# A change to a kernel

A Trainium2 kernel in raw Bass. Each change is traced through the code before it is run; then its result is given, and at the end why.

## The inputs

From the reference program:

~~~python
kernel_name = 'mk_seq_postln_d1_jaxref_r8_f0b19b'
~~~

The reference program's inputs, by name, type and shape:

~~~text
L0_attn_u: float32 [16, 256, 256]
L0_attn_W_in: float32 [256, 1288]
L0_attn_conv_w: float32 [4, 768]
L0_attn_conv_b: float32 [768]
L0_attn_dt_bias: float32 [8]
L0_attn_A_log: float32 [8]
L0_attn_D: float32 [8]
L0_attn_norm_scale: float32 [512]
L0_attn_W_out: float32 [512, 256]
L0_ffn_gate_W_packed: int32 [2048, 128]
L0_ffn_gate_scales: float32 [2048, 8]
L0_ffn_up_W_packed: int32 [2048, 128]
L0_ffn_up_scales: float32 [2048, 8]
L0_ffn_down_W_packed: int32 [256, 1024]
L0_ffn_down_scales: float32 [256, 64]
~~~

## The kernel

This version passes the check below. Parts that the changes do not touch are left out, as marked.

~~~python
from contextlib import ExitStack
import concourse.bass as bass
from concourse import mybir
ALU = mybir.AluOpType
ACT = mybir.ActivationFunctionType
F32 = mybir.dt.float32
F32R = mybir.dt.float32r
I32 = mybir.dt.int32
U16 = mybir.dt.uint16
BF16 = mybir.dt.bfloat16
P = 128
EPS = 1e-5
QUARTER_BITS = 124 << 7
USES = (["uT0", "uT1", "dt", "x4", "x5", "x0", "x1", "x2", "x3", "z0", "z1", "z2", "z3", "CB0", "XT0",
         "D0a", "D0b", "Y0", "XT1", "D1a", "D1b", "Y1", "Yoff0", "CB1", "gT0", "XT2", "D2a", "D2b",
         "op0", "gT1", "Y2", "XT3", "D3a", "D3b", "op1", "gT2", "Y3", "Yoff1", "op2", "gT3", "op3"])
CONV_ORDER = (4, 5, 0, 1, 2, 3)
SLOTS = [["uT"], ["dt", "x4", "x5"], ["x0", "x1"], ["x2", "x3"], ["z0", "z1"], ["z2", "z3"],
         ["CB0", "R0", "XT0"], ["D0"], ["R1", "Y0", "XT1"], ["D1"], ["R2", "Y1", "CB1", "gT0", "XT2"], ["D2"],
         ["R3", "op0", "gT1", "Y2", "XT3"], ["D3"], ["op1", "gT2", "Y3"], ["op2", "gT3"], ["op3", "ln1"]]
def stages(rest, slots=len(SLOTS)):
    order, at = [], 0
    for n, slot in enumerate(SLOTS):
        order += [(name, None) for name in slot]
        upto = min((n + 1) * len(rest) // slots, len(rest))
        order += [(None, r) for r in rest[at:upto]]
        at = upto
    return order
class Signal:
    def __init__(self, sem, per, base=0, step=1):
        self.sem, self.per, self.base, self.step = sem, per, base, step
    def at(self, group, k):
        return group * (self.per * self.step) + (self.base + k) * self.step
def wait(eng, signal, group, k):
    value = signal.at(group, k)
    if not isinstance(value, int) or value > 0:
        eng.wait_ge(signal.sem, value)
def mamba_ffn_kernel(nc, u, W_in, conv_w, conv_b, dt_bias, A_log, D, norm_scale, W_out,
                     gate_p, gate_s, up_p, up_s, down_p, down_s, out):
    BATCH, SEQ, DM = u.shape
    DI = norm_scale.shape[0]
    H = D.shape[0]
    HP = DI // H
    NIN = W_in.shape[1]
    FF = gate_p.shape[0]
    TOK = 512
    NT = TOK // P
    GROUPS = BATCH * SEQ // TOK
    KT = DM // P
    JT = DI // P
    CT = (NIN - H - DI) // P
    NF = FF // P
    UNITS = 12
# ... lines 54 to 57 left out
    with ExitStack() as ctx:
        def sb(name, shape, dt=F32):
            return ctx.enter_context(nc.sbuf_tensor(name, shape, dt))
        def sig(name, per, base=0, step=1):
            return Signal(ctx.enter_context(nc.semaphore(name)), per, base, step)
# ... lines 63 to 71 left out
        chan = sb("chan", [P, 34])
        dtb, a_neg, d_bc = sb("dtb", [P, H]), sb("a_neg", [P, H]), sb("d_bc", [P, H])
        half, eps, inv_di = sb("minus_half", [P, NT]), sb("eps", [P, NT]), sb("inv_di", [P, 1])
        g_sc, u_sc = sb("g_sc", [P, NF * 8]), sb("u_sc", [P, NF * 8])
        d_sc = sb("d_sc", [P, 2, 64])
        u_sb = sb("u_sb", [P, NT, DM])
        uT_hi, uT_lo = sb("uT_hi", [P, KT, TOK], F32R), sb("uT_lo", [P, KT, TOK], F32R)
        R_hi = uT_hi[:, :, :].rearrange("p k (h l) -> p (k h) l", l=P)
        R_lo = uT_lo[:, :, :].rearrange("p k (h l) -> p (k h) l", l=P)
        xbc = sb("xbc", [P, CT, TOK])
        zs = sb("zs", [P, NT, DI])
# ... lines 83 to 91 left out
        ssq, ms, rms_v, rms = (sb(name, [P, NT]) for name in ("ssq", "mean_square", "rms_v", "rms"))
        gT_hi, gT_lo = sb("gT_hi", [P, DI], F32R), sb("gT_lo", [P, DI], F32R)
        bn6, mv = sb("bn6", [P, NT, 6]), sb("mv", [P, NT, 2])
        lnv, lnr = sb("lnv", [P, NT]), sb("lnr", [P, NT])
# ... lines 96 to 100 left out
        fbn6, fmv = sb("fbn6", [P, NT, 6]), sb("fmv", [P, NT, 2])
        flnv, flnr = sb("flnv", [P, NT]), sb("flnr", [P, NT])
# ... lines 103 to 110 left out
        MB = [ctx.enter_context(nc.psum_tensor(f"mixer{b}", [P, 512], F32)) for b in range(4)]
        GB = ctx.enter_context(nc.psum_tensor("gate_bank", [P, 512], F32))
        UB = ctx.enter_context(nc.psum_tensor("up_bank", [P, 512], F32))
        OB = [ctx.enter_context(nc.psum_tensor(f"down{b}", [P, 512], F32)) for b in range(2)]
# ... lines 115 to 120 left out
        crt = sig("consts_rounded", 0)
        a_exp = sig("a_exp", 0)
        win_ok, wout_ok = sig("win_split", 0), sig("wout_split", 0)
# ... lines 124 to 129 left out
        wt_lo = sig("weights_lo", 0)
        u_in = sig("u_in", 1, step=16)
        uT_h, uT_l = sig("uT_hi_done", 2), sig("uT_lo_done", 2)
        dt_abs, dt_exp, dt_step = sig("dt_abs", 1), sig("dt_exp", 1), sig("dt_step", 18)
        dA_ok = sig("dA_split", 1)
        conv0, conv = sig("conv_first_tap", 6), sig("conv_taps", 18)
        xbc_ok, zs_ok = sig("xbc_ready", 6), sig("zs_ready", 4)
        R_ok, dec_ok, W_ok = sig("R_ready", 4), sig("decay_ready", 8), sig("W_ready", 4)
        cb_act, cb_ok = sig("cb_scalar_part", 2), sig("cb_ready", 2)
        x_ok, xt_ok = sig("xdt_ready", 4), sig("xtail_ready", 2)
        y_step = sig("y_step", 16)
        ssq_ok, rms_step = sig("ssq_ready", 4), sig("rms_step", 12)
        gT_h, gT_l = sig("gT_hi_done", 4), sig("gT_lo_done", 4)
        r_ok, ln_bn, ln_mv, ln_pow, h_ok = (sig("residual", 4), sig("ln_stats", 4), sig("ln_mean_var", 4),
                                            sig("ln_pow", 2), sig("h_ready", 4))
        G_ready, U_ready = sig("gate_ready", 17, UNITS), sig("up_ready", 17, UNITS)
        hres_ok = sig("h_res_ready", 1, step=16)
        hT_h, hT_l = sig("hT_hi_done", 2), sig("hT_lo_done", 2)
        gelu_ok, inter_ok = sig("gelu_ready", 16), sig("inter_ready", 16)
        in_h, in_l, down_ok = sig("inter_hi", 16), sig("inter_lo", 16), sig("down_done", 16)
        o_sum, o_bn, o_mv, o_pow, o_ok = (sig("out_residual", 4), sig("out_stats", 4), sig("out_mean_var", 4),
                                          sig("out_pow", 2), sig("out_ready", 4))
        stored = sig("stored", 1, step=16)
        def bank(use):
            return MB[USES.index(use) % 4]
        def ready(use):
            n = USES.index(use)
            return bank_ready[n % 4], n // 4 + 1
        def wait_ready(eng, use, g):
            s, k = ready(use)
            wait(eng, s, g, k)
# ... lines 161 to 169 left out
        def wait_bank(eng, use, g):
            n = USES.index(use)
            if n >= 4:
                s, k = read_by[USES[n - 4]]
                wait(eng, s, g, k)
            else:
                s, k = read_by[USES[n::4][-1]]
                wait(eng, s, g - 1, k)
        def f32(ap):
            return ap.bitcast(F32)
        ffn_items = [("F1", 0)] + [("unit", n) for n in range(NF)] + [("down", NF - 1), ("final", 0)]
        prep_items = [("prep", n) for n in range(UNITS)]
        def prep_dst(n, a):
            kind, i = n // 4, n % 4
            if kind < 2:
                return [w[:, a, i * 512:(i + 1) * 512].rearrange("p (q m) -> p q m", q=4)
                        for w in ((wg_hi, wg_lo), (wu_hi, wu_lo))[kind]]
            t0 = 8 * (i % 2) + a
            return [w[:, t0:t0 + 7:2, (i // 2) * P:(i // 2 + 1) * P] for w in (wd_hi, wd_lo)]
        block = ctx.enter_context(nc.Block())
        @block.sync
        def _(sp):
            sp.dma_start(rows[0:24, :], conv_w.rearrange("i (c p) -> (i c) p", p=P)).then_inc(const_in.sem, 16)
            sp.dma_start(rows[24:30, :], conv_b.rearrange("(c p) -> c p", p=P)).then_inc(const_in.sem, 16)
            sp.dma_start(rows[30:34, :], norm_scale.rearrange("(c p) -> c p", p=P)).then_inc(const_in.sem, 16)
            sp.dma_start(dtb[:, :], dt_bias.partition_broadcast(P)).then_inc(const_in.sem, 16)
            sp.dma_start(a_neg[:, :], A_log.partition_broadcast(P)).then_inc(const_in.sem, 16)
            sp.dma_start(d_bc[:, :], D.partition_broadcast(P)).then_inc(const_in.sem, 16)
            sp.dma_start(u_sb[:, :, :], u_v[0]).then_inc(u_in.sem, 16)
            sp.dma_start(win_raw, W_in.rearrange("(k p) n -> p k n", p=P)).then_inc(win_in.sem, 16)
            for sc, src in ((g_sc, gate_s), (u_sc, up_s)):
                sp.dma_start(sc[:, :].rearrange("p (b c) -> p b c", b=NF // 2),
                             src.rearrange("(b p a) c -> p b (a c)", p=P, a=2)).then_inc(const_in.sem, 16)
            sp.dma_start(d_sc[:, :, :], down_s.rearrange("(t p) b -> p t b", p=P)).then_inc(const_in.sem, 16)
            def load_codes(n):
                if n >= 2:
                    wait(sp, cstep, 0, 8 * (n - 1))
                kind, i = n // 4, n % 4
                if kind < 2:
                    src = (gate_p, up_p)[kind].rearrange("(b p a) j -> p b (a j)", p=P, a=2)[:, 2 * i:2 * i + 2, :]
                    dst = raw[:, n % 2, :].rearrange("p (b j) -> p b j", b=2)
                else:
                    src = down_p.rearrange("(t p) j -> p t j", p=P)[:, i // 2, (i % 2) * 512:(i % 2) * 512 + 512]
                    dst = raw[:, n % 2, :]
                sp.dma_start(dst, src).then_inc(codes_in[n % 2].sem, 16)
            load_codes(0)
            load_codes(1)
            sp.dma_start(wout_raw, W_out.rearrange("(j p) d -> p j d", p=P)).then_inc(wout_in.sem, 16)
            for n in range(2, UNITS):
                load_codes(n)
            def wait_for(*rises):
                values = [s.at(g, k) for s, g, k in rises]
                values = [v if isinstance(v, int) else sp.to_reg(v) for v in values]
                sp.wait_ge(win_in.sem, 16)
                for (s, _, _), v in zip(rises, values):
                    sp.wait_ge(s.sem, v)
            def load_u(g):
                wait_for((r_ok, g - 1, 4))
                sp.dma_start(u_sb[:, :, :], u_v[g]).then_inc(u_in.sem, 16)
            def store(f):
                wait_for((o_ok, f, 4))
                sp.dma_start(out_v[f], h_res[:, :, :]).then_inc(stored.sem, 16)
            def keep_h(f):
                wait_for((h_ok, f, 4), *([(stored, f, 0)] if not isinstance(f, int) or f > 0 else []))
                sp.dma_start(h_res[:, :, :], h_sb[:, :, :]).then_inc(hres_ok.sem, 16)
            load_u(1)
            keep_h(0)
            with sp.Fori(1, GROUPS - 1) as g:
                load_u(g + 1)
                store(g - 1)
                keep_h(g)
            store(GROUPS - 2)
            keep_h(GROUPS - 1)
            store(GROUPS - 1)
            wait(sp, stored, GROUPS - 1, 1)
        @block.tensor
        def _(pe):
            def mm3(dst, left, right, first, last):
                (lh, ll), (rh, rl) = left, right
                nc.tensor.matmul(dst, lh, rh, start=first, stop=False, skip_group_check=True)
                nc.tensor.matmul(dst, lh, rl, start=False, stop=False, skip_group_check=True)
                return nc.tensor.matmul(dst, ll, rh, start=False, stop=last, skip_group_check=True)
            def mixer(name, g):
                kind, i = name.rstrip("0123456789"), name[-1]
                i = int(i) if i.isdigit() else 0
                if kind == "uT":
                    wait(pe, u_in, g, 1)
                    for k in range(KT):
# ... lines 258 to 346 left out
            def down(n, f):
                wait(pe, in_l, f, n + 1)
                for t in range(NT):
                    mm = mm3(OB[t // 2][:, (t % 2) * DM:(t % 2 + 1) * DM],
                             [x[:, n % 2, t * P:(t + 1) * P] for x in (in_hi, in_lo)],
                             [w[:, n, :] for w in (wd_hi, wd_lo)], n == 0 and t % 2 == 0, n == NF - 1)
                mm.then_inc(down_ok.sem, 1)
            def ffn(kind, n, f):
                if kind == "F1":
                    wait(pe, h_ok, f, 4)
                    for k, (b, done) in enumerate(((GB, G_ready), (UB, U_ready))):
                        for t in range(NT):
                            mm = nc.tensor.transpose(b[:, t * P:(t + 1) * P], h_sb[:, t, k::2], ident[:, :])
                        mm.then_inc(done.sem, 1)
                elif kind == "unit":
                    if n == 0:
                        wait(pe, hT_l, f, 2)
                    for wh, wl, b, done, read in ((wg_hi, wg_lo, GB, G_ready, gelu_ok),
                                                  (wu_hi, wu_lo, UB, U_ready, inter_ok)):
                        if n:
                            wait(pe, read, f, n)
                        for k in range(KT):
                            mm = mm3(b[:, :], [w[:, k, n * P:(n + 1) * P] for w in (wh, wl)],
                                     [x[:, k, :] for x in (hT_hi, hT_lo)], k == 0, k == KT - 1)
                        mm.then_inc(done.sem, 1)
                    if n:
                        down(n - 1, f)
                elif kind == "down":
                    down(n, f)
            def prep(n):
                wait(pe, deq, 0, 2 * n + 2)
                for a, (b, done) in enumerate(((GB, G_ready), (UB, U_ready))):
                    if n:
                        pe.wait_ge(wt_lo.sem, 2 * n - 1 + a)
                    for q in range(4):
                        mm = nc.tensor.transpose(b[:, q * P:(q + 1) * P], wdq[:, a, q * P:(q + 1) * P], ident[:, :])
                    mm.then_inc(done.sem, 1)
            pe.wait_ge(consts.sem, 5)
            pe.wait_ge(const_in.sem, 16 * 9)
            nc.tensor.transpose(MB[0][:, 0:34], rows, ident[0:34, 0:34]).then_inc(bank_ready[0].sem, 1)
            pe.wait_ge(crt.sem, 3)
            for name, item in stages(prep_items, 12):
                if name:
                    if name == "dt":
                        pe.wait_ge(win_ok.sem, 2)
                    if name == "CB0":
                        pe.wait_ge(crt.sem, 4)
                    if name == "op0":
                        pe.wait_ge(wout_ok.sem, 1)
                    if name[0] != "R":
                        mixer(name, 0)
                else:
                    prep(item[1])
            pe.wait_ge(wt_lo.sem, 2 * UNITS)
            with pe.Fori(1, GROUPS) as g:
                for name, item in stages(ffn_items):
                    if name:
                        if name[0] != "R":
                            mixer(name, g)
                    else:
                        ffn(*item, g - 1)
            for item in ffn_items:
                ffn(*item, GROUPS - 1)
        @block.scalar
        def _(act):
            def silu(n, g):
                c = CONV_ORDER[n]
                wait(act, conv, g, 3 * n + 3)
                nc.scalar.activation(xbc[:, c, :], xbc[:, c, :], ACT.Silu).then_inc(xbc_ok.sem, 1)
            def mixer(name, g):
                kind, i = name.rstrip("0123456789"), name[-1]
                i = int(i) if i.isdigit() else 0
                if kind == "uT":
                    wait_ready(act, "D3b", g - 1)
                    for k in range(KT):
                        wait_ready(act, f"uT{k}", g)
                        nc.scalar.activation(uT_hi[:, k, :], bank(f"uT{k}")[:, :], ACT.Copy).then_inc(uT_h.sem, 1)
                elif kind == "dt":
                    wait(act, dt_abs, g, 1)
                    nc.scalar.activation(dte[:, :], dta[:, :], ACT.Exp, scale=-1.0).then_inc(dt_exp.sem, 1)
                elif kind == "x":
                    n = CONV_ORDER.index(i)
                    wait_ready(act, f"x{i}", g)
                    wait_ready(act, "XT3", g - 1)
                    nc.scalar.activation(xbc[:, i, :], bank(f"x{i}")[:, :], ACT.Identity,
                                         bias=chan[:, 24 + i:25 + i],
                                         scale=chan[:, 18 + i:19 + i]).then_inc(conv0.sem, 1)
                    if n:
                        silu(n - 1, g)
                elif kind == "z":
                    if i == 0:
                        silu(CT - 1, g)
                    wait_ready(act, f"z{i}", g)
                    wait_ready(act, f"gT{i}", g - 1)
                    wait(act, ssq_ok, g - 1, i + 1)
                    nc.scalar.activation(zs[:, i, :], bank(f"z{i}")[:, :], ACT.Silu).then_inc(zs_ok.sem, 1)
                elif kind == "CB":
                    wait_ready(act, f"CB{i}", g)
                    if i:
                        wait_ready(act, "Yoff0", g)
                    else:
                        wait_ready(act, "Yoff1", g - 1)
                    nc.scalar.activation(cb[:, 1, :], bank(f"CB{i}")[:, P:2 * P], ACT.Copy)
                    nc.scalar.activation(e2[:, i, :], bank(f"CB{i}")[:, 3 * P:3 * P + H],
                                         ACT.Exp).then_inc(cb_act.sem, 1)
                elif kind == "D":
                    if i:
                        wait_ready(act, f"Y{i - 1}", g)
                    else:
                        wait_ready(act, "Y3", g - 1)
                    for n, use in enumerate((f"D{i}a", f"D{i}b")):
                        wait_ready(act, use, g)
                        nc.scalar.activation(dec[:, 4 * n:4 * n + 4, :],
                                             bank(use)[:, :].rearrange("p (h l) -> p h l", h=4),
                                             ACT.Exp).then_inc(dec_ok.sem, 1)
                elif kind == "gT":
                    wait(act, y_step, g, (3, 8, 11, 16)[i])
                    nc.scalar.activation(y[:, i % 2, :], zs[:, i, :], ACT.Square,
                                         accum_out=ssq[:, i:i + 1]).then_inc(ssq_ok.sem, 1)
                    wait_ready(act, f"gT{i}", g)
                    if i:
                        wait_ready(act, f"op{i - 1}", g)
                    else:
                        wait_ready(act, "op3", g - 1)
                    nc.scalar.activation(gT_hi[:, :], bank(f"gT{i}")[:, :], ACT.Copy).then_inc(gT_h.sem, 1)
            def inter_hi(n, f):
                wait(act, inter_ok, f, n + 1)
                if n >= 2:
                    wait(act, down_ok, f, n - 1)
                nc.scalar.activation(in_hi[:, n % 2, :], act_sb[:, n % 2, :], ACT.Copy).then_inc(in_h.sem, 1)
            def ffn(kind, n, f):
                if kind == "F1":
                    for k, (b, done) in enumerate(((GB, G_ready), (UB, U_ready))):
                        wait(act, done, f, 1)
                        nc.scalar.activation(hT_hi[:, k, :], b[:, :], ACT.Copy).then_inc(hT_h.sem, 1)
                elif kind == "unit":
                    if n:
                        inter_hi(n - 1, f)
                    wait(act, G_ready, f, n + 2)
                    if n >= 2:
                        wait(act, in_l, f, n - 1)
                    nc.scalar.activation(act_sb[:, n % 2, :], GB[:, :], ACT.Gelu_apprx_tanh).then_inc(gelu_ok.sem, 1)
                elif kind == "down":
                    inter_hi(n, f)
            def prep(n):
                for a, (b, done) in enumerate(((GB, G_ready), (UB, U_ready))):
                    act.wait_ge(done.sem, n + 1)
                    dst, _ = prep_dst(n, a)
                    nc.scalar.activation(dst, b[:, :].rearrange("p (q m) -> p q m", q=4),
                                         ACT.Copy).then_inc(wt_hi.sem, 1)
            act.wait_ge(const_in.sem, 16 * 9)
            nc.scalar.activation(a_neg[:, :], a_neg[:, :], ACT.Exp).then_inc(a_exp.sem, 1)
            act.wait_ge(win_in.sem, 16)
            for k in range(KT):
                nc.scalar.activation(win_hi[:, k, :], win_raw[:, k, :], ACT.Copy).then_inc(win_top.sem, 1)
            act.wait_ge(wsc.sem, 4)
            nc.scalar.activation(wout_hi[:, :, :], wout_raw, ACT.Copy).then_inc(wout_top.sem, 1)
            for name, item in stages(prep_items, 12):
                if name:
                    if name == "x4":
                        act.wait_ge(crt.sem, 4)
                        act.wait_ge(win_ok.sem, 2)
                    if name == "z0":
                        act.wait_ge(wout_ok.sem, 1)
                    mixer(name, 0)
                else:
                    prep(item[1])
            with act.Fori(1, GROUPS) as g:
                for name, item in stages(ffn_items):
                    if name:
                        mixer(name, g)
                    else:
                        ffn(*item, g - 1)
            for item in ffn_items:
                ffn(*item, GROUPS - 1)
        @block.vector
        def _(dve):
            tt, ts, stt = nc.vector.tensor_tensor, nc.vector.tensor_scalar, nc.vector.scalar_tensor_tensor
            def head(ap):
                return ap.rearrange("p (h c) -> p h c", h=H)
            def mixer(name, g):
                kind, i = name.rstrip("0123456789"), name[-1]
                i = int(i) if i.isdigit() else 0
                if kind == "uT":
                    for k in range(KT):
                        wait(dve, uT_h, g, k + 1)
# ... lines 533 to 536 left out
                    def link(ins):
                        n[0] += 1
                        ins.then_inc(dt_step.sem, 1)
                        wait(dve, dt_step, g, n[0])
# ... lines 541 to 570 left out
                                  ALU.mult, ALU.add)
                        ins.then_inc(conv.sem, 1)
                        wait(dve, conv, g, 3 * n + d)
                elif kind == "CB":
                    wait(dve, cb_act, g, i + 1)
                    tt(cb[:, 0, :], bank(f"CB{i}")[:, 0:P], tri[:, :], ALU.mult)
                    tt(cb[:, 2, :], bank(f"CB{i}")[:, 2 * P:3 * P], tri[:, :], ALU.mult).then_inc(cb_ok.sem, 1)
                elif kind == "XT":
                    use = f"XT{i}"
# ... lines 580 to 640 left out
            def inter_lo(n, f):
                wait(dve, in_h, f, n + 1)
                tt(in_lo[:, n % 2, :], act_sb[:, n % 2, :], f32(in_hi[:, n % 2, :]), ALU.subtract)\
                    .then_inc(in_l.sem, 1)
            def ffn(kind, n, f):
                if kind == "F1":
                    for k, b in enumerate((GB, UB)):
                        wait(dve, hT_h, f, k + 1)
                        tt(hT_lo[:, k, :], b[:, :], f32(hT_hi[:, k, :]), ALU.subtract).then_inc(hT_l.sem, 1)
                elif kind == "unit":
                    if n:
                        inter_lo(n - 1, f)
                    wait(dve, gelu_ok, f, n + 1)
                    wait(dve, U_ready, f, n + 2)
                    tt(act_sb[:, n % 2, :], UB[:, :], act_sb[:, n % 2, :], ALU.mult).then_inc(inter_ok.sem, 1)
                elif kind == "down":
                    inter_lo(n, f)
                elif kind == "final":
                    wait(dve, down_ok, f, NF)
                    wait(dve, hres_ok, f, 1)
                    for t in range(NT):
                        tt(h_res[:, t, :], OB[t // 2][:, (t % 2) * DM:(t % 2 + 1) * DM], h_res[:, t, :],
                           ALU.add).then_inc(o_sum.sem, 1)
                    norm(h_res, fbn6, fmv, flnr, (o_sum, o_bn, o_mv, o_pow, o_ok), f)
            def prep(n):
                src = raw16[:, n % 2, :]
                c2 = code.rearrange("p a j -> p (a j)")
                o2 = other.rearrange("p a j -> p (a j)")
                s0 = 8 * n
                dve.wait_ge(codes_in[n % 2].sem, 16 * (n // 2 + 1))
                if n:
                    wait(dve, deq, 0, 2 * n)
                ts(code[:, 0, :], src, 7, 6, ALU.bitwise_and, ALU.logical_shift_left).then_inc(cstep.sem, 1)
                ts(code[:, 1, :], src, 0x70, 2, ALU.bitwise_and, ALU.logical_shift_left).then_inc(cstep.sem, 1)
                wait(dve, cstep, 0, s0 + 2)
                ts(c2, c2, QUARTER_BITS, None, ALU.bitwise_or).then_inc(cstep.sem, 1)
                wait(dve, cstep, 0, s0 + 3)
                ts(o2.bitcast(BF16), c2.bitcast(BF16), 2.0, -0.25, ALU.mult, ALU.add).then_inc(cstep.sem, 1)
                wait(dve, cstep, 0, s0 + 4)
                tt(c2.bitcast(BF16), c2.bitcast(BF16), o2.bitcast(BF16), ALU.min).then_inc(cstep.sem, 1)
                wait(dve, cstep, 0, s0 + 5)
                ts(other[:, 0, :], src, 8, 12, ALU.bitwise_and, ALU.logical_shift_left).then_inc(cstep.sem, 1)
                ts(other[:, 1, :], src, 0x80, 8, ALU.bitwise_and, ALU.logical_shift_left).then_inc(cstep.sem, 1)
                wait(dve, cstep, 0, s0 + 7)
                tt(c2, c2, o2, ALU.bitwise_or).then_inc(cstep.sem, 1)
                for a, b in enumerate((GB, UB)):
                    dve.wait_ge(wt_hi.sem, 2 * n + a + 1)
                    hi, lo = prep_dst(n, a)
                    tt(lo, b[:, :].rearrange("p (q m) -> p q m", q=4), f32(hi), ALU.subtract)\
                        .then_inc(wt_lo.sem, 1)
            dve.wait_ge(consts.sem, 5)
            nc.vector.tensor_copy(tri_r[:, :], tri[:, :]).then_inc(crt.sem, 1)
            ts(after_r[:, :], tri[:, :], -1.0, 1.0, ALU.mult, ALU.add).then_inc(crt.sem, 1)
            dve.wait_ge(bank_ready[0].sem, 1)
            nc.vector.tensor_copy(chan[:, :], MB[0][:, 0:34]).then_inc(crt.sem, 1)
            dve.wait_ge(crt.sem, 3)
            dve.wait_ge(a_exp.sem, 1)
            ts(a_neg[:, :], a_neg[:, :], -1.0, None, ALU.mult).then_inc(crt.sem, 1)
            dve.wait_ge(wout_in.sem, 16)
            for j in range(JT):
                ts(wout_raw[:, j, :], wout_raw[:, j, :], chan[:, 30 + j:31 + j], None, ALU.mult)\
                    .then_inc(wsc.sem, 1)
            for k in range(KT):
                dve.wait_ge(win_top.sem, k + 1)
                tt(win_lo[:, k, :], win_raw[:, k, :], f32(win_hi[:, k, :]), ALU.subtract).then_inc(win_ok.sem, 1)
            dve.wait_ge(wout_top.sem, 1)
            tt(wout_lo[:, :, :], wout_raw, f32(wout_hi[:, :, :]), ALU.subtract).then_inc(wout_ok.sem, 1)
            for name, item in stages(prep_items, 12):
                if name:
                    if name == "op0":
                        wait(dve, U_ready, -1, 17)
                    mixer(name, 0)
                else:
                    prep(item[1])
            with dve.Fori(1, GROUPS) as g:
                for name, item in stages(ffn_items):
                    if name:
                        mixer(name, g)
                    else:
                        ffn(*item, g - 1)
            for item in ffn_items:
                ffn(*item, GROUPS - 1)
        @block.gpsimd
        def _(pool):
            tt, ts = nc.gpsimd.tensor_tensor, nc.gpsimd.tensor_scalar
            def rsqrt(dst, tmp, var, signal, g, k, n):
                tt(tmp, var, eps[:, 0:n], ALU.add).then_inc(signal.sem, 1)
                wait(pool, signal, g, k)
                tt(dst, tmp, half[:, 0:n], ALU.pow).then_inc(signal.sem, 1)
            def mixer(name, g):
                kind, i = name.rstrip("0123456789"), name[-1]
                i = int(i) if i.isdigit() else 0
                if kind == "R":
                    if i:
                        wait_ready(pool, f"D{i - 1}b", g)
                    else:
                        wait_ready(pool, "z3", g)
                    wait(pool, dA_ok, g, 1)
                    mask = tri[:, :].unsqueeze(1).to_broadcast([P, H, P])
                    for R, step in ((R_hi, dA_hi), (R_lo, dA_lo)):
                        ins = tt(R, mask, f32(step[:, i, :]).unsqueeze(2).to_broadcast([P, H, P]), ALU.mult)
                    ins.then_inc(R_ok.sem, 1)
                elif kind == "gT":
                    wait(pool, ssq_ok, g, i + 1)
                    tt(ms[:, i:i + 1], ssq[:, i:i + 1], inv_di[:, :], ALU.mult).then_inc(rms_step.sem, 1)
                    wait(pool, rms_step, g, 3 * i + 1)
                    rsqrt(rms[:, i:i + 1], rms_v[:, i:i + 1], ms[:, i:i + 1], rms_step, g, 3 * i + 2, 1)
                elif kind == "ln":
                    wait(pool, ln_mv, g, 4)
                    rsqrt(lnr[:, :], lnv[:, :], mv[:, :, 1], ln_pow, g, 1, NT)
            def ffn(kind, n, f):
                if kind == "final":
                    wait(pool, o_mv, f, 4)
                    rsqrt(flnr[:, :], flnv[:, :], fmv[:, :, 1], o_pow, f, 1, NT)
            def prep(n):
                sc = (g_sc[:, (n % 4) * 32:(n % 4 + 1) * 32], u_sc[:, (n % 4) * 32:(n % 4 + 1) * 32],
                      d_sc[:, (n % 4) // 2, (n % 2) * 32:(n % 2 + 1) * 32])[n // 4]
                wait(pool, cstep, 0, 8 * n + 8)
                if n:
                    pool.wait_ge(U_ready.sem, n)
                for a in range(2):
                    tt(wdq[:, a, :].rearrange("p (b k) -> p b k", b=32),
                       code[:, a, :].bitcast(BF16).rearrange("p (b k) -> p b k", b=32),
                       sc.unsqueeze(2).to_broadcast([P, 32, 16]), ALU.mult).then_inc(deq.sem, 1)
            nc.gpsimd.memset(ident[:, :], 0.0).then_inc(consts.sem, 1)
            nc.gpsimd.memset(tri[:, :], 1.0).then_inc(consts.sem, 1)
            nc.gpsimd.memset(half[:, :], -0.5)
            nc.gpsimd.memset(eps[:, :], EPS)
            nc.gpsimd.memset(inv_di[:, :], 1.0 / DI).then_inc(consts.sem, 1)
            pool.wait_ge(consts.sem, 3)
            nc.gpsimd.affine_select(out=ident[:, :], in_=ident[:, :], compare_op=ALU.not_equal, fill=1.0, base=0,
                                    pattern=[[-1, P]], channel_multiplier=1).then_inc(consts.sem, 1)
            nc.gpsimd.affine_select(out=tri[:, :], in_=tri[:, :], compare_op=ALU.is_ge, fill=0.0, base=0,
                                    pattern=[[1, P]], channel_multiplier=-1).then_inc(consts.sem, 1)
            pool.wait_ge(consts.sem, 5)
            pool.wait_ge(const_in.sem, 16 * 9)
            for sc in (g_sc[:, :], u_sc[:, :], d_sc[:, :, :]):
                ts(sc, sc, 4.0, None, ALU.mult).then_inc(quad.sem, 1)
            pool.wait_ge(quad.sem, 3)
            for name, item in stages(prep_items, 12):
                if name:
                    mixer(name, 0)
                else:
                    prep(item[1])
            with pool.Fori(1, GROUPS) as g:
                for name, item in stages(ffn_items):
                    if name:
                        mixer(name, g)
                    else:
                        ffn(*item, g - 1)
            for item in ffn_items:
                ffn(*item, GROUPS - 1)
_INS = ["L0_attn_u", "L0_attn_W_in", "L0_attn_conv_w", "L0_attn_conv_b", "L0_attn_dt_bias", "L0_attn_A_log",
        "L0_attn_D", "L0_attn_norm_scale", "L0_attn_W_out", "L0_ffn_gate_W_packed", "L0_ffn_gate_scales",
        "L0_ffn_up_W_packed", "L0_ffn_up_scales", "L0_ffn_down_W_packed", "L0_ffn_down_scales"]
_OUTS = [((16, 256, 256), "float32")]
def kernel(**inputs):
# ... lines 798 to 803 left out
    for name in _INS:
        a = _np.ascontiguousarray(inputs[name])
        arrays[f"in_{name}_dram"] = a
        args.append(nc.dram_tensor(f"in_{name}_dram", a.shape, _mybir.dt.from_np(a.dtype), kind="ExternalInput").ap())
    for i, (shape, dtype) in enumerate(_OUTS):
        dt = _mybir.dt.from_np(_np.dtype(dtype))
        args.append(nc.dram_tensor(f"out_{i}_dram", shape, dt, kind="ExternalOutput").ap())
# ... lines 811 to 815 left out
~~~

## The check

Each version is built for the chip and then run in the instruction-level simulator with its race detector on. The run must end, and the outputs must be finite and agree with the reference within bounds. A version can fail by a data race, a semaphore race, a deadlock, NaN or inf, wrong values, a read of memory that it has not written, or a refusal by the build. The simulator fills memory that was never written with NaN and refuses most reads of bytes that still belong to an earlier tile.

## Change 1, to the kernel above

~~~diff
--- before.py
+++ after.py
@@ -15,17 +15,20 @@
          "D0a", "D0b", "Y0", "XT1", "D1a", "D1b", "Y1", "Yoff0", "CB1", "gT0", "XT2", "D2a", "D2b",
          "op0", "gT1", "Y2", "XT3", "D3a", "D3b", "op1", "gT2", "Y3", "Yoff1", "op2", "gT3", "op3"])
 CONV_ORDER = (4, 5, 0, 1, 2, 3)
-SLOTS = [["uT"], ["dt", "x4", "x5"], ["x0", "x1"], ["x2", "x3"], ["z0", "z1"], ["z2", "z3"],
-         ["CB0", "R0", "XT0"], ["D0"], ["R1", "Y0", "XT1"], ["D1"], ["R2", "Y1", "CB1", "gT0", "XT2"], ["D2"],
+SLOTS = [["dt", "x4", "x5"], ["x0", "x1"], ["x2", "x3"], ["z0", "z1"], ["z2", "z3"], ["CB0", "R0", "XT0"],
+         ["D0"], ["R1", "Y0", "XT1"], ["D1"], ["R2", "Y1", "CB1", "gT0", "XT2"], ["D2"],
          ["R3", "op0", "gT1", "Y2", "XT3"], ["D3"], ["op1", "gT2", "Y3"], ["op2", "gT3"], ["op3", "ln1"]]
-def stages(rest, slots=len(SLOTS)):
+def stages(kind, count):
     order, at = [], 0
     for n, slot in enumerate(SLOTS):
-        order += [(name, None) for name in slot]
-        upto = min((n + 1) * len(rest) // slots, len(rest))
-        order += [(None, r) for r in rest[at:upto]]
+        order += [("mixer", name) for name in slot]
+        upto = (n + 1) * count // len(SLOTS)
+        order += [(kind, r) for r in range(at, upto)]
         at = upto
     return order
+def split_name(name):
+    kind = name.rstrip("0123456789")
+    return kind, int(name[len(kind):] or 0)
 class Signal:
     def __init__(self, sem, per, base=0, step=1):
         self.sem, self.per, self.base, self.step = sem, per, base, step
@@ -72,6 +75,7 @@
         chan = sb("chan", [P, 34])
         dtb, a_neg, d_bc = sb("dtb", [P, H]), sb("a_neg", [P, H]), sb("d_bc", [P, H])
         half, eps, inv_di = sb("minus_half", [P, NT]), sb("eps", [P, NT]), sb("inv_di", [P, 1])
+        eps4 = sb("eps4", [P, 1])
         g_sc, u_sc = sb("g_sc", [P, NF * 8]), sb("u_sc", [P, NF * 8])
         d_sc = sb("d_sc", [P, 2, 64])
         u_sb = sb("u_sb", [P, NT, DM])
@@ -133,6 +137,7 @@
         dt_abs, dt_exp, dt_step = sig("dt_abs", 1), sig("dt_exp", 1), sig("dt_step", 18)
         dA_ok = sig("dA_split", 1)
         conv0, conv = sig("conv_first_tap", 6), sig("conv_taps", 18)
+        x_tanh, z_tanh = sig("x_tanh", 6), sig("z_tanh", 4)
         xbc_ok, zs_ok = sig("xbc_ready", 6), sig("zs_ready", 4)
         R_ok, dec_ok, W_ok = sig("R_ready", 4), sig("decay_ready", 8), sig("W_ready", 4)
         cb_act, cb_ok = sig("cb_scalar_part", 2), sig("cb_ready", 2)
@@ -177,8 +182,28 @@
                 wait(eng, s, g - 1, k)
         def f32(ap):
             return ap.bitcast(F32)
-        ffn_items = [("F1", 0)] + [("unit", n) for n in range(NF)] + [("down", NF - 1), ("final", 0)]
-        prep_items = [("prep", n) for n in range(UNITS)]
+        def run(g, last, mixer, ffn, prep=None):
+            for kind, item in stages(*(("prep", UNITS) if prep else ("unit", NF))):
+                if kind == "mixer":
+                    mixer(item, g)
+                elif kind == "prep":
+                    prep(item)
+                else:
+                    ffn(kind, item, g - 1)
+            if not last:
+                mixer("uT", g + 1)
+            if not prep:
+                ffn("down", NF - 2, g - 1)
+            ffn("F1", 0, g)
+            if not prep:
+                ffn("down", NF - 1, g - 1)
+                ffn("final", 0, g - 1)
+        def run_end(ffn):
+            for n in range(NF):
+                ffn("unit", n, GROUPS - 1)
+            for n in (NF - 2, NF - 1):
+                ffn("down", n, GROUPS - 1)
+            ffn("final", 0, GROUPS - 1)
         def prep_dst(n, a):
             kind, i = n // 4, n % 4
             if kind < 2:
@@ -250,8 +275,7 @@
                 nc.tensor.matmul(dst, lh, rl, start=False, stop=False, skip_group_check=True)
                 return nc.tensor.matmul(dst, ll, rh, start=False, stop=last, skip_group_check=True)
             def mixer(name, g):
-                kind, i = name.rstrip("0123456789"), name[-1]
-                i = int(i) if i.isdigit() else 0
+                kind, i = split_name(name)
                 if kind == "uT":
                     wait(pe, u_in, g, 1)
                     for k in range(KT):
@@ -354,6 +378,11 @@
             def ffn(kind, n, f):
                 if kind == "F1":
                     wait(pe, h_ok, f, 4)
+                    if isinstance(f, int) and f == 0:
+                        pe.wait_ge(wt_lo.sem, 2 * UNITS)
+                    else:
+                        wait(pe, gelu_ok, f - 1, NF)
+                        wait(pe, inter_ok, f - 1, NF)
                     for k, (b, done) in enumerate(((GB, G_ready), (UB, U_ready))):
                         for t in range(NT):
                             mm = nc.tensor.transpose(b[:, t * P:(t + 1) * P], h_sb[:, t, k::2], ident[:, :])
@@ -369,10 +398,18 @@
                             mm = mm3(b[:, :], [w[:, k, n * P:(n + 1) * P] for w in (wh, wl)],
                                      [x[:, k, :] for x in (hT_hi, hT_lo)], k == 0, k == KT - 1)
                         mm.then_inc(done.sem, 1)
-                    if n:
-                        down(n - 1, f)
+                    if n >= 2:
+                        down(n - 2, f)
                 elif kind == "down":
                     down(n, f)
+            def first_mixer(name, g):
+                if name == "dt":
+                    pe.wait_ge(win_ok.sem, 2)
+                if name == "CB0":
+                    pe.wait_ge(crt.sem, 5)
+                if name == "op0":
+                    pe.wait_ge(wout_ok.sem, 1)
+                mixer(name, g)
             def prep(n):
                 wait(pe, deq, 0, 2 * n + 2)
                 for a, (b, done) in enumerate(((GB, G_ready), (UB, U_ready))):
@@ -384,38 +421,24 @@
             pe.wait_ge(consts.sem, 5)
             pe.wait_ge(const_in.sem, 16 * 9)
             nc.tensor.transpose(MB[0][:, 0:34], rows, ident[0:34, 0:34]).then_inc(bank_ready[0].sem, 1)
-            pe.wait_ge(crt.sem, 3)
-            for name, item in stages(prep_items, 12):
-                if name:
-                    if name == "dt":
-                        pe.wait_ge(win_ok.sem, 2)
-                    if name == "CB0":
-                        pe.wait_ge(crt.sem, 4)
-                    if name == "op0":
-                        pe.wait_ge(wout_ok.sem, 1)
-                    if name[0] != "R":
-                        mixer(name, 0)
-                else:
-                    prep(item[1])
-            pe.wait_ge(wt_lo.sem, 2 * UNITS)
-            with pe.Fori(1, GROUPS) as g:
-                for name, item in stages(ffn_items):
-                    if name:
-                        if name[0] != "R":
-                            mixer(name, g)
-                    else:
-                        ffn(*item, g - 1)
-            for item in ffn_items:
-                ffn(*item, GROUPS - 1)
+            pe.wait_ge(crt.sem, 4)
+            mixer("uT", 0)
+            run(0, False, first_mixer, ffn, prep)
+            with pe.Fori(1, GROUPS - 1) as g:
+                run(g, False, mixer, ffn)
+            run(GROUPS - 1, True, mixer, ffn)
+            run_end(ffn)
         @block.scalar
         def _(act):
-            def silu(n, g):
+            def tanh(n, g):
                 c = CONV_ORDER[n]
                 wait(act, conv, g, 3 * n + 3)
-                nc.scalar.activation(xbc[:, c, :], xbc[:, c, :], ACT.Silu).then_inc(xbc_ok.sem, 1)
+                wait(act, ssq_ok, g - 1, NT)
+                if n >= 2:
+                    wait(act, xbc_ok, g, n - 1)
+                nc.scalar.activation(y[:, n % 2, :], xbc[:, c, :], ACT.Tanh).then_inc(x_tanh.sem, 1)
             def mixer(name, g):
-                kind, i = name.rstrip("0123456789"), name[-1]
-                i = int(i) if i.isdigit() else 0
+                kind, i = split_name(name)
                 if kind == "uT":
                     wait_ready(act, "D3b", g - 1)
                     for k in range(KT):
@@ -432,14 +455,15 @@
                                          bias=chan[:, 24 + i:25 + i],
                                          scale=chan[:, 18 + i:19 + i]).then_inc(conv0.sem, 1)
                     if n:
-                        silu(n - 1, g)
+                        tanh(n - 1, g)
                 elif kind == "z":
                     if i == 0:
-                        silu(CT - 1, g)
+                        tanh(CT - 1, g)
                     wait_ready(act, f"z{i}", g)
                     wait_ready(act, f"gT{i}", g - 1)
                     wait(act, ssq_ok, g - 1, i + 1)
-                    nc.scalar.activation(zs[:, i, :], bank(f"z{i}")[:, :], ACT.Silu).then_inc(zs_ok.sem, 1)
+                    nc.scalar.activation(zs[:, i, :], bank(f"z{i}")[:, :], ACT.Tanh, scale=0.5)\
+                        .then_inc(z_tanh.sem, 1)
                 elif kind == "CB":
                     wait_ready(act, f"CB{i}", g)
                     if i:
@@ -486,7 +510,7 @@
                     if n >= 2:
                         wait(act, in_l, f, n - 1)
                     nc.scalar.activation(act_sb[:, n % 2, :], GB[:, :], ACT.Gelu_apprx_tanh).then_inc(gelu_ok.sem, 1)
-                elif kind == "down":
+                elif kind == "down" and n == NF - 1:
                     inter_hi(n, f)
             def prep(n):
                 for a, (b, done) in enumerate(((GB, G_ready), (UB, U_ready))):
@@ -494,6 +518,13 @@
                     dst, _ = prep_dst(n, a)
                     nc.scalar.activation(dst, b[:, :].rearrange("p (q m) -> p q m", q=4),
                                          ACT.Copy).then_inc(wt_hi.sem, 1)
+            def first_mixer(name, g):
+                if name == "x4":
+                    act.wait_ge(crt.sem, 5)
+                    act.wait_ge(win_ok.sem, 2)
+                if name == "z0":
+                    act.wait_ge(wout_ok.sem, 1)
+                mixer(name, g)
             act.wait_ge(const_in.sem, 16 * 9)
             nc.scalar.activation(a_neg[:, :], a_neg[:, :], ACT.Exp).then_inc(a_exp.sem, 1)
             act.wait_ge(win_in.sem, 16)
@@ -501,32 +532,23 @@
                 nc.scalar.activation(win_hi[:, k, :], win_raw[:, k, :], ACT.Copy).then_inc(win_top.sem, 1)
             act.wait_ge(wsc.sem, 4)
             nc.scalar.activation(wout_hi[:, :, :], wout_raw, ACT.Copy).then_inc(wout_top.sem, 1)
-            for name, item in stages(prep_items, 12):
-                if name:
-                    if name == "x4":
-                        act.wait_ge(crt.sem, 4)
-                        act.wait_ge(win_ok.sem, 2)
-                    if name == "z0":
-                        act.wait_ge(wout_ok.sem, 1)
-                    mixer(name, 0)
-                else:
-                    prep(item[1])
-            with act.Fori(1, GROUPS) as g:
-                for name, item in stages(ffn_items):
-                    if name:
-                        mixer(name, g)
-                    else:
-                        ffn(*item, g - 1)
-            for item in ffn_items:
-                ffn(*item, GROUPS - 1)
+            mixer("uT", 0)
+            run(0, False, first_mixer, ffn, prep)
+            with act.Fori(1, GROUPS - 1) as g:
+                run(g, False, mixer, ffn)
+            run(GROUPS - 1, True, mixer, ffn)
+            run_end(ffn)
         @block.vector
         def _(dve):
             tt, ts, stt = nc.vector.tensor_tensor, nc.vector.tensor_scalar, nc.vector.scalar_tensor_tensor
             def head(ap):
                 return ap.rearrange("p (h c) -> p h c", h=H)
+            def silu(n, g):
+                c = CONV_ORDER[n]
+                wait(dve, x_tanh, g, n + 1)
+                stt(xbc[:, c, :], y[:, n % 2, :], 1.0, xbc[:, c, :], ALU.add, ALU.mult).then_inc(xbc_ok.sem, 1)
             def mixer(name, g):
-                kind, i = name.rstrip("0123456789"), name[-1]
-                i = int(i) if i.isdigit() else 0
+                kind, i = split_name(name)
                 if kind == "uT":
                     for k in range(KT):
                         wait(dve, uT_h, g, k + 1)
@@ -571,6 +593,14 @@
                                   ALU.mult, ALU.add)
                         ins.then_inc(conv.sem, 1)
                         wait(dve, conv, g, 3 * n + d)
+                    if n:
+                        silu(n - 1, g)
+                elif kind == "z":
+                    if i == 0:
+                        silu(CT - 1, g)
+                    wait(dve, z_tanh, g, i + 1)
+                    stt(zs[:, i, :], zs[:, i, :], 1.0, bank(f"z{i}")[:, :], ALU.add, ALU.mult)\
+                        .then_inc(zs_ok.sem, 1)
                 elif kind == "CB":
                     wait(dve, cb_act, g, i + 1)
                     tt(cb[:, 0, :], bank(f"CB{i}")[:, 0:P], tri[:, :], ALU.mult)
@@ -653,7 +683,7 @@
                     wait(dve, gelu_ok, f, n + 1)
                     wait(dve, U_ready, f, n + 2)
                     tt(act_sb[:, n % 2, :], UB[:, :], act_sb[:, n % 2, :], ALU.mult).then_inc(inter_ok.sem, 1)
-                elif kind == "down":
+                elif kind == "down" and n == NF - 1:
                     inter_lo(n, f)
                 elif kind == "final":
                     wait(dve, down_ok, f, NF)
@@ -688,12 +718,17 @@
                     hi, lo = prep_dst(n, a)
                     tt(lo, b[:, :].rearrange("p (q m) -> p q m", q=4), f32(hi), ALU.subtract)\
                         .then_inc(wt_lo.sem, 1)
+            def first_mixer(name, g):
+                if name == "op0":
+                    dve.wait_ge(U_ready.sem, UNITS)
+                mixer(name, g)
             dve.wait_ge(consts.sem, 5)
             nc.vector.tensor_copy(tri_r[:, :], tri[:, :]).then_inc(crt.sem, 1)
             ts(after_r[:, :], tri[:, :], -1.0, 1.0, ALU.mult, ALU.add).then_inc(crt.sem, 1)
             dve.wait_ge(bank_ready[0].sem, 1)
-            nc.vector.tensor_copy(chan[:, :], MB[0][:, 0:34]).then_inc(crt.sem, 1)
-            dve.wait_ge(crt.sem, 3)
+            ts(chan[:, 0:30], MB[0][:, 0:30], 0.5, None, ALU.mult).then_inc(crt.sem, 1)
+            nc.vector.tensor_copy(chan[:, 30:34], MB[0][:, 30:34]).then_inc(crt.sem, 1)
+            dve.wait_ge(crt.sem, 4)
             dve.wait_ge(a_exp.sem, 1)
             ts(a_neg[:, :], a_neg[:, :], -1.0, None, ALU.mult).then_inc(crt.sem, 1)
             dve.wait_ge(wout_in.sem, 16)
@@ -705,31 +740,21 @@
                 tt(win_lo[:, k, :], win_raw[:, k, :], f32(win_hi[:, k, :]), ALU.subtract).then_inc(win_ok.sem, 1)
             dve.wait_ge(wout_top.sem, 1)
             tt(wout_lo[:, :, :], wout_raw, f32(wout_hi[:, :, :]), ALU.subtract).then_inc(wout_ok.sem, 1)
-            for name, item in stages(prep_items, 12):
-                if name:
-                    if name == "op0":
-                        wait(dve, U_ready, -1, 17)
-                    mixer(name, 0)
-                else:
-                    prep(item[1])
-            with dve.Fori(1, GROUPS) as g:
-                for name, item in stages(ffn_items):
-                    if name:
-                        mixer(name, g)
-                    else:
-                        ffn(*item, g - 1)
-            for item in ffn_items:
-                ffn(*item, GROUPS - 1)
+            mixer("uT", 0)
+            run(0, False, first_mixer, ffn, prep)
+            with dve.Fori(1, GROUPS - 1) as g:
+                run(g, False, mixer, ffn)
+            run(GROUPS - 1, True, mixer, ffn)
+            run_end(ffn)
         @block.gpsimd
         def _(pool):
             tt, ts = nc.gpsimd.tensor_tensor, nc.gpsimd.tensor_scalar
-            def rsqrt(dst, tmp, var, signal, g, k, n):
-                tt(tmp, var, eps[:, 0:n], ALU.add).then_inc(signal.sem, 1)
+            def rsqrt(dst, tmp, var, least, signal, g, k, n):
+                tt(tmp, var, least, ALU.add).then_inc(signal.sem, 1)
                 wait(pool, signal, g, k)
                 tt(dst, tmp, half[:, 0:n], ALU.pow).then_inc(signal.sem, 1)
             def mixer(name, g):
-                kind, i = name.rstrip("0123456789"), name[-1]
-                i = int(i) if i.isdigit() else 0
+                kind, i = split_name(name)
                 if kind == "R":
                     if i:
                         wait_ready(pool, f"D{i - 1}b", g)
@@ -744,14 +769,15 @@
                     wait(pool, ssq_ok, g, i + 1)
                     tt(ms[:, i:i + 1], ssq[:, i:i + 1], inv_di[:, :], ALU.mult).then_inc(rms_step.sem, 1)
                     wait(pool, rms_step, g, 3 * i + 1)
-                    rsqrt(rms[:, i:i + 1], rms_v[:, i:i + 1], ms[:, i:i + 1], rms_step, g, 3 * i + 2, 1)
+                    rsqrt(rms[:, i:i + 1], rms_v[:, i:i + 1], ms[:, i:i + 1], eps4[:, :], rms_step, g,
+                          3 * i + 2, 1)
                 elif kind == "ln":
                     wait(pool, ln_mv, g, 4)
-                    rsqrt(lnr[:, :], lnv[:, :], mv[:, :, 1], ln_pow, g, 1, NT)
+                    rsqrt(lnr[:, :], lnv[:, :], mv[:, :, 1], eps[:, :], ln_pow, g, 1, NT)
             def ffn(kind, n, f):
                 if kind == "final":
                     wait(pool, o_mv, f, 4)
-                    rsqrt(flnr[:, :], flnv[:, :], fmv[:, :, 1], o_pow, f, 1, NT)
+                    rsqrt(flnr[:, :], flnv[:, :], fmv[:, :, 1], eps[:, :], o_pow, f, 1, NT)
             def prep(n):
                 sc = (g_sc[:, (n % 4) * 32:(n % 4 + 1) * 32], u_sc[:, (n % 4) * 32:(n % 4 + 1) * 32],
                       d_sc[:, (n % 4) // 2, (n % 2) * 32:(n % 2 + 1) * 32])[n // 4]
@@ -766,6 +792,7 @@
             nc.gpsimd.memset(tri[:, :], 1.0).then_inc(consts.sem, 1)
             nc.gpsimd.memset(half[:, :], -0.5)
             nc.gpsimd.memset(eps[:, :], EPS)
+            nc.gpsimd.memset(eps4[:, :], 4 * EPS)
             nc.gpsimd.memset(inv_di[:, :], 1.0 / DI).then_inc(consts.sem, 1)
             pool.wait_ge(consts.sem, 3)
             nc.gpsimd.affine_select(out=ident[:, :], in_=ident[:, :], compare_op=ALU.not_equal, fill=1.0, base=0,
@@ -777,19 +804,11 @@
             for sc in (g_sc[:, :], u_sc[:, :], d_sc[:, :, :]):
                 ts(sc, sc, 4.0, None, ALU.mult).then_inc(quad.sem, 1)
             pool.wait_ge(quad.sem, 3)
-            for name, item in stages(prep_items, 12):
-                if name:
-                    mixer(name, 0)
-                else:
-                    prep(item[1])
-            with pool.Fori(1, GROUPS) as g:
-                for name, item in stages(ffn_items):
-                    if name:
-                        mixer(name, g)
-                    else:
-                        ffn(*item, g - 1)
-            for item in ffn_items:
-                ffn(*item, GROUPS - 1)
+            run(0, False, mixer, ffn, prep)
+            with pool.Fori(1, GROUPS - 1) as g:
+                run(g, False, mixer, ffn)
+            run(GROUPS - 1, True, mixer, ffn)
+            run_end(ffn)
 _INS = ["L0_attn_u", "L0_attn_W_in", "L0_attn_conv_w", "L0_attn_conv_b", "L0_attn_dt_bias", "L0_attn_A_log",
         "L0_attn_D", "L0_attn_norm_scale", "L0_attn_W_out", "L0_ffn_gate_W_packed", "L0_ffn_gate_scales",
         "L0_ffn_up_W_packed", "L0_ffn_up_scales", "L0_ffn_down_W_packed", "L0_ffn_down_scales"]
~~~

### Trace

1. The diff in order.
   - `SLOTS` loses `["uT"]`; `stages(kind, count)` now spreads items over `len(SLOTS)` slots; `split_name` is new.
   - `eps4` [P,1] is a new SBUF tensor, and `x_tanh` (6) and `z_tanh` (4) are new semaphores.
   - `run` and `run_end` replace the item lists. `uT` of g+1, `F1` of g and the last two `down`s move to the end of a group.
   - Tensor: `F1` gains waits on `wt_lo` or `gelu_ok`/`inter_ok`; `down` lags by two units; `first_mixer` holds the setup waits; `crt` thresholds become 4 and 5.
   - Scalar: Silu becomes Tanh into `y[:, n % 2, :]` and `zs`; `inter_hi` runs in "down" only for NF-1; `first_mixer` is added.
   - Vector: `silu` and a "z" branch use `stt`; `chan` is written in two parts; `first_mixer` waits `U_ready` for UNITS at op0.
   - GpSimd: `rsqrt` takes `least`; `eps4` gets a memset; the loop shape is new.

2. `crt` counts. The increments are `tri_r`, `after_r`, `chan[:, 0:30]`, `chan[:, 30:34]` and `a_neg`, five in all. The tensor queue waits 4 before reusing `MB[0]`, so both reads of that bank are finished. The scalar queue waits 5 before x4, which covers `chan` and `a_neg`. The thresholds agree.

3. Arithmetic of the tanh form. Columns 0:30 of `chan` hold 24 conv weights and 6 biases, so halving them gives x' = x/2, and (tanh(x')+1)·x' = silu(x). For z, `scale=0.5` gives tanh(z/2), and (tanh+1)·z is 2·silu(z). The gated value doubles, its mean square is fourfold, and `4 * EPS` matches, so the normalised value is unchanged. Columns 30:34, the norm scale, are copied unhalved. The values hold.

4. Operands and first writers. The z `stt` reads `zs` in SBUF and `bank(f"z{i}")` in PSUM: one PSUM tensor input, within the Trainium skill's PSUM rule. `eps4` gets its memset before the `inv_di` memset that raises `consts`, and `pool.wait_ge(consts.sem, 3)` follows. The `least` operands are [P,1] for `eps4[:, :]` and [P,NT] for `eps[:, :]`, matching `var` in each call.

5. Can `y` be overwritten while still read? tanh(0) and tanh(1) write slots 0 and 1. tanh(2) waits `xbc_ok` 1, which is silu(0) finished; tanh(5) waits 4, which is silu(3). From the preceding group, `wait(act, ssq_ok, g - 1, NT)` covers the last Square. For g=0 the value is 0 and the wait is skipped. The vector `silu(n)` waits `x_tanh` n+1 before its in-place write of `xbc`. The protocol closes.

6. Does the x chain circulate? Scalar x at n=1 writes its first tap, then tanh(0) waits `conv` 3, which vector raised in its n=0 step. Vector at n=1 waits `conv0` 2, runs its taps, then silu(0) waits `x_tanh` 1. At n=5, tanh(4) waits `conv` 15 and `xbc_ok` 3; both come from earlier vector steps. At z0, tanh(5) waits `conv` 18 and `xbc_ok` 4, and vector reaches silu(5) after silu(4). No cycle here.

7. Prep schedule. The old call was `stages(prep_items, 12)`: with 12 slots as divisor, one prep followed each of the first 12 slots, indices 0 to 11. Index 12 was the slot holding op0, so all 12 preps stood before op0. The new line is `upto = (n + 1) * count // len(SLOTS)` with count 12. The new list is: 0 dt, 1 x0, 2 x2, 3 z0, 4 z2, 5 CB0, 6 D0, 7 R1, 8 D1, 9 R2, 10 D2, 11 R3/op0, 12 D3, 13 op1, 14 op2, 15 op3. Its length is 16.
   - After slot 0: 12//16 = 0 preps.
   - After slot 1: 24//16 = 1.
   - After slot 7: 96//16 = 6.
   - After slot 10: 132//16 = 8.
   - After slot 11: 144//16 = 9.
   - After slot 15: 12.
   So when a queue reaches op0, only prep(0) to prep(7) stand before it.

8. Is anything at op0 dependent on all twelve preps? Vector has `if name == "op0": dve.wait_ge(U_ready.sem, UNITS)`, a wait for 12. The old `wait(dve, U_ready, -1, 17)` evaluates to -17 + 12 + 17 = 12, so the threshold is unchanged while the schedule around it moved. `U_ready` rises by one per tensor `prep(n)`, and otherwise only in `F1` and `unit`, both after the first group's preps on that queue. With eight preps it can be 8.

9. Can prep(8) to prep(11) run elsewhere while vector waits? Tensor `prep(8)` opens with `wait(pe, deq, 0, 2 * n + 2)`, a wait for 18. `deq` rises twice per GpSimd prep, and eight preps give 16. GpSimd `prep(8)` opens with `wait(pool, cstep, 0, 8 * n + 8)`, a wait for 72. `cstep` rises only in vector `prep`, eight per call, so it stands at 64. The next increment is in vector `prep(8)`, placed after slot 11 and therefore behind the waiting op0 on the same queue. The cycle is vector op0 → `U_ready` 12 → tensor prep(8) → `deq` 18 → GpSimd prep(8) → `cstep` 72 → vector prep(8), behind op0. No schedule breaks it.

10. Could another path raise `U_ready`? Tensor `F1` for group 0 stands after all of `stages` in `run` and also waits `wt_lo` 24, which the vector preps raise. It cannot be reached. The cycle stands.

11. Remaining places, briefly. SP issues load_u(1), which needs `r_ok` of group 0, so it stalls with the rest. In later groups, tensor `F1` would wait for `gelu_ok` and `inter_ok` at NF before reusing `GB` and `UB`. `down` would lag two units, with `inter_hi`/`inter_lo` of NF-1 issued once, on "down" NF-1. Scalar's wait of `down_ok` n-1 at inter_hi(n) is met by down(n-2), which tensor issues in unit n, and scalar reaches inter_hi(n) in unit n+1. These are consistent. Bank release for z depends on `read_by`, whose lines are left out.

12. Weighing. The tanh rewrite and its handshakes close. The stop at op0 in group 0 is met on every schedule, before any output is stored, and nothing printed earlier races. The forecast is a deadlock in the first group, with vector holding for `U_ready` 12 while it can only be 8.

Verdict before the run: it deadlocks (chance of passing: 3 in 100).

### Result

The version deadlocked.

~~~text
DeadlockException: Deadlock detected!
simulate(): machine quiescent with 7 timeline(s) still parked — deadlock:
  Core 0: DVE waits for PE, PE waits for PL, PL waits for DVE.
  The program has branches, so an instruction said to be still to come may never run.
  Core 0: DVE is stuck at I-3814 (EventSemaphore, just before kernel.py:653): up_ready (Sem153) is 8 and must be >= 12. PE I-467 (Matmult, kernel.py:419) would add 1, but comes 8 instructions after I-458, where PE is stuck; 54 more instructions would add to it.
  Core 0: PE is stuck at I-458 (EventSemaphore, just before kernel.py:419): dequantized (Sem119) is 16 and must be >= 18. PL I-5080 (TensorTensor, kernel.py:788) would add 1, but comes 1 instruction after I-5079, where PL is stuck; 7 more instructions would add to it.
  Core 0: PL is stuck at I-5079 (EventSemaphore, just before kernel.py:788): code_step (Sem117) is 64 and must be >= 72. DVE I-3830 (TensorScalarPtr, kernel.py:703) would add 1, but comes 11 instructions after I-3814, where DVE is stuck; 31 more instructions would add to it.
  Core 0: SP is stuck at I-83 (DMACopy, kernel.py:239): code_step (Sem117) is 64 and must be >= 72. DVE I-3830 (TensorScalarPtr, kernel.py:703) would add 1, but comes 11 instructions after I-3814, where DVE is stuck; 31 more instructions would add to it.
  Core 0: ACT is stuck at I-2752 (Activation, kernel.py:519): gate_ready (Sem152) is 8 and must be >= 9. PE I-462 (Matmult, kernel.py:419) would add 1, but comes 4 instructions after I-458, where PE is stuck; 54 more instructions would add to it.
~~~

## Trying a fix

Steps 7 to 9 found this cycle: DVE holds op0 at up_ready 8 of 12, PE at dequantized 16 of 18, PL at code_step 64 of 72. All twelve preps must again precede op0's slot, index 11; the wait stays, as it likely guards reused memory.

~~~diff
--- before.py
+++ after.py
@@ -19,9 +19,9 @@
          ["D0"], ["R1", "Y0", "XT1"], ["D1"], ["R2", "Y1", "CB1", "gT0", "XT2"], ["D2"],
          ["R3", "op0", "gT1", "Y2", "XT3"], ["D3"], ["op1", "gT2", "Y3"], ["op2", "gT3"], ["op3", "ln1"]]
-def stages(kind, count):
+def stages(kind, count, slots):
     order, at = [], 0
     for n, slot in enumerate(SLOTS):
         order += [("mixer", name) for name in slot]
-        upto = (n + 1) * count // len(SLOTS)
+        upto = min((n + 1) * count // slots, count)
         order += [(kind, r) for r in range(at, upto)]
         at = upto
@@ -184,5 +184,5 @@
             return ap.bitcast(F32)
         def run(g, last, mixer, ffn, prep=None):
-            for kind, item in stages(*(("prep", UNITS) if prep else ("unit", NF))):
+            for kind, item in stages(*(("prep", UNITS, 11) if prep else ("unit", NF, len(SLOTS)))):
                 if kind == "mixer":
                     mixer(item, g)
~~~

After slot 10 the count is 132//11 = 12, so `U_ready` can reach 12 before op0 on every queue. One slot takes two preps, whose handshakes follow queue order. Later groups keep one unit per slot. The remaining risk is what the stop hid: `F1` and `uT` at the group's end, the lagging `down`, and bank or memory reuse in left-out lines. The printed handshakes there close, so a pass is likely. Chance of passing: 85 in 100.

The patched version passed the check.

The pass confirms that twelve preps before `op0` release the wait; the patched version was not run on a chip. It cures the fault and keeps the wait. It gives up interleaving preps with the slots from `op0` on, and prep(10) and prep(11) now stand together after slot 10. That the wait guards reused memory was a guess at left-out lines, which no run tested. The literal 11 should be derived from `SLOTS`, or another slot edit can break it again.

## Why change 1 failed

The rule comes from the code and the message: a queue cannot pass a wait whose increments depend on later work of that same queue. Before the change, the divisor 12 protected this wait, because `op0` stood in slot 12 and one prep followed each of the twelve slots before it. A chip would hang as well (not run); the Trainium skill's "Debugging Trainium Hangs" lists unsatisfiable waits as a cause of kernel hangs.

The trace in hindsight. The forecast of a deadlock was right, and steps 7 to 9 decided it. One side remark in step 11 is false: "SP issues load_u(1), which needs `r_ok` of group 0, so it stalls with the rest". SP never gets that far: it is parked in `load_codes(10)`, whose `wait(sp, cstep, 0, 8 * (n - 1))` asks for 72. Step 6's "Vector at n=1 waits `conv0` 2" rests on left-out lines. The stop at `op0` showed that the tanh handshakes before it do not block; the later-group order of `F1` and `down` is supported by the patched version's pass.

To carry over. When a change removes a slot or alters the divisor that interleaves setup work with pipeline stages, recount how many setup items precede each wait on their total, and check that none of the remaining ones sits behind that wait on the same queue.
